# A change to a kernel

A Trainium2 kernel in Tile. Each change is traced through the code before it is run; then its result is given, and at the end why.

## The kernel

This version passes the check below.

~~~python
from bisect import bisect
from contextlib import ExitStack
import concourse.bass as bass
import concourse.tile as tile
from concourse import mybir
from concourse.masks import make_identity
from concourse._compat import with_exitstack
F32 = mybir.dt.float32
BF16 = mybir.dt.bfloat16
FP8 = mybir.dt.float8e3
I32 = mybir.dt.int32
U32 = mybir.dt.uint32
U16 = mybir.dt.uint16
U8 = mybir.dt.uint8
SIZES = {F32: 4, I32: 4, U32: 4, BF16: 2, U16: 2, FP8: 1, U8: 1}
AF = mybir.ActivationFunctionType
ALU = mybir.AluOpType
AX = mybir.AxisListType
P = 128
N_TOK, TOK_D = 32, 300
N_MH, EMB = 20, 64
ROW = EMB + 1
D1, D2, D3 = 1024, 512, 256
TOK_GROUP = 2
TOK_LAG = 3
TOK_BUFS = 6
HOT_BUFS = 2
LEAD = 0.7
LANES = 8
WAKE = 27
EARLY = 3
BLOCK = 256
LAYER_TILES = 4
TWOS, ONES = 8, 4
SLOTS = 2 * LAYER_TILES
FRONT_STEPS = 24
FRONT_PACE = 2.0
TILE_STEPS = 10.4
TILE_STEPS_SUMS = 8.5
TILE_STEPS_LAST = 9.0
STORE_LAG = 2
H2_CHUNKS = (0, 1, 2, 4)
HALF = P // 2
UPPER = 256.0
COUNT = 64.0
N_SMALL = 3 * N_MH + 4
ONEHOT = 6
SPLIT = 7
PART = 3 * SPLIT
STEPS = -(-HALF // ONEHOT)
TABLE_PACE = 1.5
LAYER_TIME = 2.5
SMALL = ("e1", "o4", "e2", "e3", "o1", "o2", "o3")
WIDE_IN_FRONT = ("mh1", "mh3", "oh2", "oh4")
COLUMN = {f: k * ROW for k, f in enumerate(("e1", "e2", "e3", "o1", "o2", "o3", "o4"))}
TOK_AT = 7 * ROW
WIDE_AT = COLUMN["o4"]
G_COLS = TOK_AT + TOK_D
IDX_MH = N_TOK
IDX_COLS = N_TOK + N_SMALL
class Instruction:
    __slots__ = ("emit", "sequencer", "stream", "tick", "waits", "known", "signals", "value", "batch")
    def __init__(self, emit, sequencer, stream):
        self.emit, self.sequencer, self.stream = emit, sequencer, stream
        self.signals = False
        self.batch = [self]
    def knows(self, stream):
        return self.tick if stream == self.stream else self.known.get(stream, 0)
class Queue:
    def __init__(self, program, name, engine):
        self.program, self.name, self.engine = program, name, engine
    def __getattr__(self, method):
        def record(*args, **operands):
            aps = [x for x in args if isinstance(x, bass.AP)]
            named = {k: x for k, x in operands.items() if isinstance(x, bass.AP)}
            outs = [named.pop("out")] if "out" in named else [aps.pop(0)]
            call = getattr(self.engine, method)
            return self.program.record(
                lambda: call(*args, **operands), self.name, self.name, aps + list(named.values()), outs
            )
        return record
class Program:
    def __init__(self, tc):
        self.tc, self.nc = tc, tc.nc
        self.engines = {
            "PE": self.nc.tensor,
            "DVE": self.nc.vector,
            "ACT": self.nc.scalar,
            "POOL": self.nc.gpsimd,
            "SP": self.nc.sync,
        }
        self.tensor, self.vector, self.scalar, self.gpsimd = (
            Queue(self, name, self.engines[name]) for name in ("PE", "DVE", "ACT", "POOL")
        )
        self.streams, self.in_order, self.ticks, self.members = {}, [], [], []
        for name in ("PE", "DVE", "ACT", "POOL"):
            self.stream(name, True)
        self.known = {name: {} for name in self.engines}
        self.accesses, self.program = {}, []
        self.lanes = 0
        self.taken = {}
        self.work, self.borders = [0], []
    def stream(self, name, in_order=False):
        if name not in self.streams:
            self.streams[name] = len(self.in_order)
            self.in_order.append(in_order)
            self.ticks.append(0)
            self.members.append([])
        return self.streams[name]
    @staticmethod
    def region(ap):
        size = SIZES[ap.dtype]
        pitch = size_of(ap.tensor)
        at = int(ap.offset) * size
        p0, b0 = divmod(at, pitch)
        dims = [(int(step), int(n)) for step, n in ap.ap]
        span = sum((n - 1) * abs(step) for step, n in dims[1:])
        stripe = (0, 0, 0)
        free = [(step, n) for step, n in dims[1:] if n > 1]
        if len(free) > 1 and all(step > 0 for step, _ in free):
            outer = max(free)
            width = 1 + sum((n - 1) * step for step, n in free if (step, n) != outer)
            at = b0 % (outer[0] * size)
            if at + width * size <= outer[0] * size:
                stripe = (outer[0] * size, at, at + width * size)
        return p0, p0 + dims[0][1], b0, b0 + (span + 1) * size, stripe
    @staticmethod
    def apart(one, other):
        return one[0] == other[0] > 0 and (one[2] <= other[1] or other[2] <= one[1])
    @staticmethod
    def covers(one, other):
        return not one[0] or one[0] == other[0] and one[1] <= other[1] and other[2] <= one[2]
    def record(self, emit, sequencer, stream, reads, writes, clear=(), batch=None):
        ins = Instruction(emit, sequencer, self.stream(stream))
        if batch is not None:
            batch.append(ins)
            ins.batch = batch
        needed = {}
        def need(other):
            other = other.batch[-1]
            if other.batch is ins.batch:
                return
            if other.stream == ins.stream and stream == "PE":
                return
            best = needed.get(other.stream)
            if best is None or best.tick < other.tick:
                needed[other.stream] = other
        regions = [(self.region(ap), ap.tensor.name, False) for ap in reads if on_chip(ap)]
        regions += [(self.region(ap), ap.tensor.name, True) for ap in writes if on_chip(ap)]
        for (p0, p1, b0, b1, one), name, write in regions:
            for (q0, q1, c0, c1, two, wrote, _), other in self.accesses.get(name, {}).items():
                if (write or wrote) and p0 < q1 and q0 < p1 and b0 < c1 and c0 < b1:
                    if not self.apart(one, two):
                        need(other)
            if name in self.taken and not write and sequencer != "PE":
                banks, bank = self.taken.pop(name)
                banks.free.append(bank)
        for other in clear:
            need(other)
        known = self.known[sequencer]
        waits = [o for s, o in needed.items() if known.get(s, 0) < o.tick]
        waits = [
            o
            for o in waits
            if not any(d is not o and d.knows(o.stream) >= o.tick for d in waits)
        ]
        if waits:
            known = dict(known)
            for o in waits:
                for s, tick in o.known.items():
                    if known.get(s, 0) < tick:
                        known[s] = tick
                known[o.stream] = max(known.get(o.stream, 0), o.tick)
                o.signals = True
            self.known[sequencer] = known
        ins.waits = waits
        self.ticks[ins.stream] += 1
        ins.tick = self.ticks[ins.stream]
        ins.known = known
        self.members[ins.stream].append(ins)
        if stream == "PE":
            columns = columns_of(writes[0])
            passes = 4 if all(ap.dtype == F32 for ap in reads) else 1
            self.work.append(self.work[-1] + columns * passes)
        for region, name, write in regions:
            p0, p1, b0, b1, stripe = region
            held = self.accesses.setdefault(name, {})
            if write:
                for key in [
                    k
                    for k in held
                    if p0 <= k[0] and k[1] <= p1 and b0 <= k[2] and k[3] <= b1
                    and self.covers(stripe, k[4])
                ]:
                    if held[key] is not ins:
                        del held[key]
        for region, name, write in regions:
            self.accesses[name][(*region, write, ins.stream)] = ins
        self.program.append(ins)
        return ins
    def dma(self, queue, lane=None, **operands):
        name = "SP" if queue is self.nc.sync else "ACT"
        clear = ()
        if lane is None:
            lane = f"lane{self.lanes % LANES}"
            self.lanes += 1
            before = self.members[self.stream(lane)]
            clear = before[-1:]
        out, in_ = operands["out"], operands["in_"]
        return self.record(lambda: queue.dma_start(**operands), name, lane, [in_], [out], clear)
    def step_begins(self):
        self.borders.append(self.work[-1])
    def matmul_at(self, step):
        k = int(step)
        if not 1 <= k < len(self.borders):
            return ()
        begin = self.borders[k]
        length = (self.borders[k + 1] if k + 1 < len(self.borders) else 2 * begin - self.borders[k - 1]) - begin
        place = bisect(self.work, begin + (step - k) * length) - 1
        members = self.members[self.stream("PE")]
        return (members[min(max(place, 1), len(members)) - 1],)
    def gather(self, lane, out, table, index, batch, buffer, clear=()):
        def emit():
            return self.nc.gpsimd.indirect_dma_start(
                out=out,
                out_offset=None,
                in_=table,
                in_offset=bass.IndirectOffsetOnAxis(ap=index, axis=0),
            )
        ins = self.record(emit, "POOL", lane, [index], [out if batch else buffer], clear, batch)
        ins.waits.sort(key=lambda o: o not in clear)
        return ins
    def emit(self, last):
        semaphores = {}
        counts = [0] * len(self.in_order)
        def semaphore(s):
            if s not in semaphores:
                name = next(n for n, k in self.streams.items() if k == s)
                semaphores[s] = self.tc.alloc_semaphore(f"sem_{name}")
            return semaphores[s]
        for s, ordered in enumerate(self.in_order):
            if any(not ordered or i.signals for i in self.members[s]):
                semaphore(s)
        def wait(engine, waits):
            for k in range(0, len(waits), 2):
                ins = engine.wait_ge(semaphore(waits[k].stream), waits[k].value)
                for o in waits[k + 1 : k + 2]:
                    ins.wait_op(semaphore(o.stream), o.value, "sem-ge")
        with self.tc.tile_critical():
            for ins in self.program:
                engine, waits = self.engines[ins.sequencer], ins.waits
                wait(engine, waits[1:])
                made = ins.emit()
                for o in waits[:1]:
                    made.wait_op(semaphore(o.stream), o.value, "sem-ge")
                s = ins.stream
                if not self.in_order[s]:
                    counts[s] += 16
                    made.then_inc(semaphore(s), 16)
                elif ins.signals:
                    counts[s] += 1
                    made.then_inc(semaphore(s), 1)
                ins.value = counts[s]
                assert counts[s] < 32768
            wait(self.engines["SP"], last)
def columns_of(ap):
    n = 1
    for _, size in list(ap.ap)[1:]:
        n *= int(size)
    return n
def size_of(tensor):
    n = 1
    for d in list(tensor.shape)[1:]:
        n *= int(d)
    return n * SIZES[tensor.dtype]
def on_chip(ap):
    return ap.space in (bass.MemoryType.SB, bass.MemoryType.PSUM)
class Banks:
    def __init__(self, program, pool, shape, name, bufs):
        self.program = program
        self.free = [
            pool.tile(shape, F32, name=f"{name}{k}", tag=f"{name}{k}") for k in range(bufs)
        ]
    def next(self):
        if not self.free:
            self.flush()
        bank = self.free.pop(0)
        self.program.taken[bank.tensor.name] = (self, bank)
        return bank
class Ring:
    def __init__(self, pool, shape, dtype, name, bufs):
        self.all = [
            pool.tile(shape, dtype, name=f"{name}{k}", tag=f"{name}{k}") for k in range(bufs)
        ]
        self.used = 0
    def next(self):
        self.used += 1
        return self.all[(self.used - 1) % len(self.all)]
    @property
    def slot(self):
        return (self.used - 1) % len(self.all)
@with_exitstack
def kernel_body(
    ctx: ExitStack,
    tc: tile.TileContext,
    idx: bass.AP,
    word: bass.AP,
    mh1: bass.AP,
    mh2: bass.AP,
    mh3: bass.AP,
    oh1: bass.AP,
    oh2: bass.AP,
    oh3: bass.AP,
    oh4: bass.AP,
    w1: bass.AP,
    b1: bass.AP,
    w2: bass.AP,
    b2: bass.AP,
    w3: bass.AP,
    b3: bass.AP,
    wd: bass.AP,
    bd: bass.AP,
    out: bass.AP,
):
    nc = tc.nc
    B = out.shape[0]
    NSUB, N = BLOCK // P, LAYER_TILES * P
    M1, M2, M3 = D1 // P, D2 // P, D3 // P
    NK = 6
    tables = {"e1": mh1, "o4": oh4, "e2": mh2, "e3": mh3, "o1": oh1, "o2": oh2, "o3": oh3}
    slices, n_h = {}, 0
    for f in SMALL:
        n = -(-tables[f].shape[0] // P)
        slices[f] = (n_h, n_h + n)
        n_h += n
    program = Program(tc)
    core, nc = nc, program
    pool = ctx.enter_context(tc.tile_pool(name="sbuf", bufs=1))
    psum = ctx.enter_context(tc.tile_pool(name="psum", bufs=1, space=bass.MemoryType.PSUM))
    def tile_of(shape, dtype, name):
        return pool.tile(shape, dtype, name=name, tag=name)
    tokp = Ring(pool, [P, TOK_GROUP * TOK_D], F32, "tok_rows", TOK_BUFS)
    idxp = Ring(pool, [P, NSUB, N_TOK], I32, "it", 4)
    ix_tile = tile_of([P, 2, N_SMALL], I32, "ix")
    low_tile = tile_of([P, max(2 * N_SMALL, n_h)], I32, "low")
    keys_tile = tile_of([P, max(4 * N_SMALL, n_h)], BF16, "keys")
    scp = Ring(pool, [P, P, 2, 2], BF16, "sc", 2)
    ohp = Ring(pool, [P, 2 * ONEHOT, n_h], BF16, "hot", HOT_BUFS)
    cp = Ring(pool, [P, n_h, HALF], U16, "cnt", 2)
    gp = Ring(pool, [P, G_COLS], F32, "g", 3)
    wp = Ring(pool, [P, 1], F32, "wide", 2)
    x_ring = tile_of([P, SLOTS, NK, P], F32, "x")
    shared = {
        "even": x_ring.rearrange("p s k c -> p (s k c)")[:, (SLOTS - 2) * NK * P :],
        "odd": tile_of([P, max(M1 * N, PART * ROW)], F32, "odd"),
    }
    ps_h = Banks(program, psum, [P, 512], "ph", 2)
    ps_c = Banks(program, psum, [P, 2, 512], "pc", 2)
    pg_tile = psum.tile([P, 512], F32, name="pg", tag="pg")
    own = psum.tile([P, 512], F32, name="own", tag="own")
    chunk_rows = [
        [(0, 300, 428)],
        [(0, 428, 556)],
        [(0, 556, 684)],
        [(1, 684, 748), (1 + EMB, 0, TOK_D - 2 * P)],
        [(0, TOK_D - 2 * P, TOK_D - P)],
        [(0, TOK_D - P, TOK_D)],
    ]
    chunk_k = [max(at + b - a for at, a, b in rows) for rows in chunk_rows]
    chunk_at = [1, 1 + 2 * ROW, 1 + 4 * ROW, WIDE_AT, G_COLS - 2 * P, G_COLS - P]
    N_EARLY = 3
    def sync_dma(**operands):
        return program.dma(core.sync, **operands)
    ident = tile_of([P, P], F32, "ident")
    make_identity(nc, ident)
    ident_bf = tile_of([P, P], BF16, "ident_bf")
    nc.vector.tensor_copy(ident_bf, ident)
    scale = tile_of([P, NK], F32, "scale")
    nc.vector.memset(scale, 1.0)
    nc.vector.memset(scale[:, 0:1], 1.0 / N_MH)
    nc.vector.memset(scale[0:EMB, 1:2], 1.0 / N_MH)
    nc.vector.memset(scale[:, 4:6], 1.0 / N_TOK)
    nc.vector.tensor_reduce(scale[:, 3:4], ident[:, 0 : 1 + EMB], AX.X, ALU.add)
    nc.vector.tensor_scalar(
        scale[:, 3:4], scale[:, 3:4], 1.0 - 1.0 / N_TOK, 1.0 / N_TOK, op0=ALU.mult, op1=ALU.add
    )
    tok_sum = own[:, 128 : 128 + TOK_D]
    iota_i = low_tile[:, 0:n_h]
    nc.gpsimd.iota(iota_i, pattern=[[1, n_h]], base=0, channel_multiplier=0)
    iota_s = keys_tile[:, 0:n_h]
    nc.vector.tensor_copy(iota_s, iota_i)
    nc.vector.tensor_copy(own[:, 0 : n_h // 2], iota_s.bitcast(F32))
    iota = own[:, 0 : n_h // 2].bitcast(BF16)
    first = tile_of([P, 1, N_SMALL], I32, "first")
    lookups = [("e1", N_MH), ("e2", N_MH), ("e3", N_MH), ("o1", 1), ("o2", 1), ("o3", 1), ("o4", 1)]
    at = 0
    for f, n in lookups:
        nc.vector.memset(first[:, :, at : at + n], slices[f][0])
        at += n
    terms = tile_of([P, n_h, 3 * ROW], BF16, "terms")
    early_use = gp.all[-1]
    minus_count = early_use[:, 0 : P // 2].bitcast(BF16)
    nc.vector.tensor_single_scalar(minus_count, ident, -1.0 / COUNT, op=ALU.mult)
    zeros = early_use[:, P // 2 : P // 2 + ROW]
    nc.vector.memset(zeros, 0.0)
    def load_tables(part0, tag):
        raw = shared[tag][:, 0 : PART * ROW].rearrange("p (h d) -> p h d", d=ROW)
        for f in SMALL:
            table, (h0, h1) = tables[f], slices[f]
            full, rest = divmod(table.shape[0], P)
            a, b = max(h0, part0), min(h0 + full, part0 + PART)
            if a < b:
                sync_dma(
                    out=raw[:, a - part0 : b - part0, :],
                    in_=table[(a - h0) * P : (b - h0) * P, :].rearrange("(h p) d -> p h d", p=P),
                )
            if rest and part0 <= h0 + full < part0 + PART:
                sync_dma(out=raw[rest:P, h0 + full - part0, :], in_=zeros[rest:P, :])
                sync_dma(out=raw[0:rest, h0 + full - part0, :], in_=table[full * P :, :])
        return raw
    def convert_tables():
        tags = ("even", "odd")
        parts = range(0, n_h, PART)
        raws = [load_tables(parts[k], tags[k]) for k in range(2)]
        yield
        pieces = []
        for k, part0 in enumerate(parts):
            for at in range(part0, min(part0 + PART, n_h), SPLIT):
                pieces.append((k, at, min(at + SPLIT, part0 + PART, n_h)))
        def term(p, c):
            _, a, b = pieces[p]
            return terms[:, a:b, c * ROW : (c + 1) * ROW]
        def rows(p):
            k, a, b = pieces[p]
            return raws[k][:, a - parts[k] : b - parts[k], :]
        def make(p, c):
            if c == 0:
                nc.scalar.activation(term(p, 0), rows(p), AF.Copy, scale=COUNT)
                return
            _, a, b = pieces[p]
            left = ps_h.next()[:, 0 : (b - a) * ROW].rearrange("p (h d) -> p h d", d=ROW)
            nc.tensor.matmul(left, ident, rows(p), start=True, stop=False)
            for k in range(c):
                nc.tensor.matmul(left, minus_count, term(p, k), start=False, stop=(k == c - 1))
            nc.scalar.activation(term(p, c), left, AF.Copy, scale=COUNT)
        for step in range(len(pieces) + 2):
            for c in (2, 1, 0):
                if 0 <= step - c < len(pieces):
                    make(step - c, c)
            k, _, b = pieces[min(max(step - 2, 0), len(pieces) - 1)]
            if step >= 2 and b in parts and k + 2 < len(parts):
                raws.append(load_tables(parts[k + 2], tags[k % 2]))
            yield 1
    w1_sb = tile_of([P, NK, D1], F32, "w1_sb")
    w2_sb = tile_of([P, M1, D2], F32, "w2_sb")
    w3_sb = tile_of([P, M2, D3], F32, "w3_sb")
    wd_sb = tile_of([P, M3], F32, "wd_sb")
    b1_sb = tile_of([P, M1], F32, "b1_sb")
    b2_sb = tile_of([P, M2], F32, "b2_sb")
    b3_sb = tile_of([P, M3], F32, "b3_sb")
    bd_sb = tile_of([1, 1], F32, "bd_sb")
    def load_weights():
        nc.vector.memset(w1_sb[0:1, 3, :], 0.0)
        for k, rows in enumerate(chunk_rows):
            for at, a, b in rows:
                sync_dma(out=w1_sb[at : at + b - a, k, :], in_=w1[a:b, :])
        sync_dma(out=w2_sb, in_=w2.rearrange("(k p) m -> p k m", p=P))
        sync_dma(out=w3_sb, in_=w3.rearrange("(k p) m -> p k m", p=P))
        for sb, dram in ((wd_sb, wd), (b1_sb, b1), (b2_sb, b2), (b3_sb, b3), (bd_sb, bd)):
            sync_dma(out=sb, in_=dram)
    g_of = {}
    def features(t):
        if t not in g_of:
            g_of[t] = gp.next()
        return g_of[t]
    tiles_all = B // P
    n_groups = N_TOK // TOK_GROUP
    n_all = B // P * n_groups + TOK_LAG
    summed = set()
    token_indices = {}
    def add_up(t, q, rows):
        a, b = rows
        if q == 0:
            nc.vector.tensor_add(tok_sum, a, b)
        else:
            nc.vector.tensor_add(tok_sum, tok_sum, a)
            to = tok_sum
            if q == n_groups - 1:
                to = features(t)[:, TOK_AT:G_COLS]
                summed.add(t)
            nc.vector.tensor_add(to, tok_sum, b)
    def tokens():
        under_way = []
        for n in range(n_all):
            if n < n_all - TOK_LAG:
                t, q = divmod(n, n_groups)
                it = token_indices[t // NSUB][:, t % NSUB, :].bitcast(U32)
                tok_rows, batch = tokp.next(), []
                rows = []
                for r in range(TOK_GROUP):
                    j = q * TOK_GROUP + r
                    rows.append(tok_rows[:, r * TOK_D : (r + 1) * TOK_D])
                    at = (n + (r + 0.5) / TOK_GROUP - front) / pace + FRONT_STEPS
                    clear = program.matmul_at(at - LEAD) if n >= front else ()
                    program.gather(
                        f"gather{tokp.slot}", rows[-1], word, it[:, j : j + 1], batch, tok_rows, clear
                    )
                under_way.append((t, q, rows))
            if n >= TOK_LAG:
                add_up(*under_way.pop(0))
            yield 1
    def load_indices(blk):
        b0 = blk * BLOCK
        it = idxp.next()
        sync_dma(
            out=it, in_=idx[b0 : b0 + BLOCK, 0:N_TOK].rearrange("(s p) c -> p s c", p=P)
        )
        ix = ix_tile
        sync_dma(
            out=ix, in_=idx[b0 : b0 + BLOCK, IDX_MH:IDX_COLS].rearrange("(p f) c -> p f c", f=2)
        )
        token_indices[blk] = it
        return ix
    def lookup_keys(ix):
        low = low_tile[:, 0 : 2 * N_SMALL].rearrange("p (w c) -> p w c", w=2)
        nc.vector.tensor_single_scalar(low, ix, P - 1, op=ALU.bitwise_and)
        nc.vector.tensor_single_scalar(ix, ix, 7, op=ALU.logical_shift_right)
        keys = keys_tile[:, 0 : 4 * N_SMALL].rearrange("p (w c) -> p w c", w=2)
        view = keys.rearrange("p w (f c) -> p w f c", f=2)
        nc.vector.tensor_copy(view[:, 0], low)
        nc.vector.tensor_add(view[:, 1], ix, first.to_broadcast([P, 2, N_SMALL]))
        return keys
    def key_columns(keys):
        two = ps_c.next()
        pk = two[:, 0, 0:P].bitcast(BF16).rearrange("p (w c) -> p w c", w=2)
        for w in range(2):
            nc.tensor.transpose(pk[:, w, :], keys[:, w, :], ident_bf)
        sc = scp.next()
        def evict():
            nc.vector.tensor_copy(
                sc.rearrange("p c w d -> p w c d"), pk.unsqueeze(3).to_broadcast([P, 2, P, 2])
            )
        return sc, evict
    def one_hots(sc, s, i):
        b = i * ONEHOT
        rows = min(ONEHOT, HALF - b)
        hot = ohp.next()
        shape = [P, 2 * rows, n_h // 2, 2]
        at = s * HALF + b
        nc.vector.tensor_tensor(
            hot[:, 0 : 2 * rows, :].rearrange("p i (n d) -> p i n d", d=2),
            iota.rearrange("p (n d) -> p n d", d=2).unsqueeze(1).to_broadcast(shape),
            sc[:, at : at + rows].rearrange("p b w d -> p (b w) d").unsqueeze(2).to_broadcast(shape),
            ALU.is_equal,
        )
        upper = hot.rearrange("p (k w) n -> p k w n", w=2)[HALF:P, 0:rows, 0, 0:P]
        nc.scalar.activation(upper, upper, AF.Copy, scale=UPPER)
        return hot
    def counts(cnt, hot, i):
        b = i * ONEHOT
        rows = min(ONEHOT, HALF - b)
        n = rows // 2
        pc = ps_c.next()
        for k in range(rows):
            at = k % n * n_h
            nc.tensor.matmul(
                pc[:, k // n, at : at + n_h], hot[:, 2 * k, 0:P], hot[:, 2 * k + 1, :], start=True, stop=True
            )
        nc.scalar.activation(
            cnt[:, :, b : b + rows].rearrange("l h (g k) -> l h g k", g=2),
            pc[:, :, 0 : n * n_h].rearrange("l g (k h) -> l h g k", h=n_h),
            AF.Copy,
        )
    def field_columns(g, pair):
        a, b = COLUMN[pair[0]], COLUMN[pair[-1]]
        by_field = g[:, 0:TOK_AT].rearrange("p (f d) -> p f d", d=ROW)
        return by_field[:, a // ROW : b // ROW + 1 : max((b - a) // ROW, 1)]
    def small_sums(t, cnt):
        by_slice = cnt.bitcast(FP8)
        for i in (0, 2, 4, 6):
            pair = SMALL[i : i + 2]
            n = len(pair)
            pg = pg_tile[:, 0 : 2 * 3 * ROW].rearrange("p (f d) -> p f d", f=2)
            def evict(pair=pair, n=n, pg=pg):
                nc.vector.tensor_reduce(
                    field_columns(features(t), pair),
                    pg[:, 0:n, :].rearrange("p f (c d) -> p f d c", c=3),
                    AX.X,
                    ALU.add,
                )
            for j, f in enumerate(pair):
                h0, h1 = slices[f]
                for h in range(h0, h1):
                    nc.tensor.matmul(
                        pg[:, j, :], by_slice[:, h, :], terms[:, h, :], start=(h == h0), stop=(h == h1 - 1)
                    )
                    yield evict if f == pair[-1] and h == h1 - 1 else None
    def wide_term(g):
        wide = wp.next()
        nc.vector.tensor_reduce(
            wide,
            g[:, 2 * ROW - 1 : 8 * ROW - 1].rearrange("p (c d) -> p c d", d=2 * ROW)[:, :, 0:2],
            AX.XY,
            ALU.add,
        )
        nc.vector.tensor_add(g[:, WIDE_AT : WIDE_AT + 1], wide, g[:, 0:1])
    class Block:
        def __init__(self, first, n):
            self.first, self.n, self.missing = first, n * P, NK * n
            at = first % SLOTS
            self.x = x_ring[:, at : at + n]
        def transpose(self, t, ks):
            at = t - self.first
            g = features(t)
            n = 3
            banks = len(ks) // n
            if banks > 1:
                two = ps_c.next()
            else:
                two = ps_h.next()[:, 0 : n * P].unsqueeze(1)
            pt = two[:, :, 0 : n * P].rearrange("p a (c b) -> p a c b", c=n)
            for j, k in enumerate(ks):
                c = chunk_at[k]
                nc.tensor.transpose(pt[:, j // n, j % n, :], g[:, c : c + P], ident)
            self.missing -= len(ks)
            def evict():
                nc.vector.tensor_tensor(
                    self.x[:, at, ks[0] : ks[-1] + 1, :].rearrange("p (a c) b -> p a c b", a=banks),
                    pt,
                    scale[:, ks[0] : ks[-1] + 1]
                    .rearrange("p (a c) -> p a c", a=banks)
                    .unsqueeze(3)
                    .to_broadcast([P, banks, n, P]),
                    ALU.mult,
                )
            return evict
        def chunk(self, k):
            return self.x[: chunk_k[k], :, k, :]
        def wide(self):
            return self.x[0:1, :, 3, :]
    def early_part(block):
        part = []
        for pair in range(2):
            two = ps_c.next()
            part += [two[:, 0, :], two[:, 1, :]]
        part.append(pg_tile)
        for m, to in enumerate(part):
            for k in range(N_EARLY):
                nc.tensor.matmul(
                    to[:, 0 : block.n],
                    w1_sb[: chunk_k[k], k, m * P : (m + 1) * P],
                    block.chunk(k)[:, 0],
                    start=(k == 0),
                    stop=False,
                )
        return part
    pending, rows_out, stores = [], [], []
    def flush_rows():
        while rows_out:
            rows_out.pop(0)()
    def flush_stores(all_of_them=False):
        for entry in list(stores):
            entry[0] -= 1
            if all_of_them or entry[0] < 0:
                stores.remove(entry)
                entry[1]()
    def flush_outputs():
        while pending:
            pending.pop(0)()
    ps_h.flush = flush_outputs
    def N_of(src):
        return src.shape[-1] * (src.shape[1] if len(src.shape) == 3 else 1)
    def layer(dst, weights, bias, srcs, n_out, part=None):
        n = N_of(srcs[0])
        for m in range(n_out):
            if rows_out:
                if m:
                    flush_rows()
                else:
                    flush_outputs()
            begun = part is not None and m < len(part)
            ph = part[m] if begun else ps_h.next()
            for k, src in enumerate(srcs):
                if begun and k < N_EARLY:
                    continue
                if k == len(srcs) - 1:
                    flush_outputs()
                to = ph[:, 0:n]
                if len(src.shape) == 3:
                    to = to.rearrange("p (a b) -> p a b", b=P)
                nc.tensor.matmul(
                    to,
                    weights[: src.shape[0], k, m * P : (m + 1) * P],
                    src,
                    start=(k == 0),
                    stop=(k == len(srcs) - 1),
                )
                if k < len(srcs) - 1:
                    yield 1
            def evict(m=m, ph=ph):
                to, of = dst(m), ph[:, 0:n]
                if len(to.shape) == 3:
                    of = of.rearrange("p (a b) -> p a b", b=P)
                nc.scalar.activation(to, of, AF.Relu, bias=bias[:, m : m + 1])
            pending.append(evict)
            yield 1
    def mlp(block, part=None):
        n = block.n
        odd = shared["odd"].rearrange("p (m n) -> p m n", n=N)
        def h13(m):
            return odd[:, m, 0:n]
        def h2(m):
            return block.x[:, :, H2_CHUNKS[m], :]
        yield from layer(h13, w1_sb, b1_sb, [block.chunk(k) for k in range(NK)], M1, part)
        yield from layer(h2, w2_sb, b2_sb, [h13(k) for k in range(M1)], M2)
        flush_outputs()
        yield from layer(h13, w3_sb, b3_sb, [h2(k) for k in range(M2)], M3)
        def finish():
            po = ps_h.next()
            po = po[0:1, 0:n].rearrange("o (a b) -> o a b", b=P)
            y = block.wide()
            nc.tensor.matmul(po, ident[0:1, 0:1], y, start=True, stop=False)
            for k in range(M3):
                nc.tensor.matmul(
                    po,
                    wd_sb[:, k : k + 1],
                    h13(k).rearrange("p (a b) -> p a b", b=P),
                    start=False,
                    stop=(k == M3 - 1),
                )
            nc.scalar.activation(y, po, AF.Sigmoid, bias=bd_sb)
            b0 = block.first * P
            def store():
                sync_dma(out=out[b0 : b0 + n, :].rearrange("(a b) o -> o a b", b=P), in_=y)
            stores.append([STORE_LAG, store])
        rows_out.append(finish)
    class Paced:
        def __init__(self, gen, size=1):
            self.gen, self.size, self.done = gen, size, 0
        def to(self, size):
            while self.done < size:
                work = next(self.gen, self)
                if work is self:
                    return
                self.done += (work or 0) * self.size
        def finish(self):
            for _ in self.gen:
                pass
    n_of = {f: slices[f][1] - slices[f][0] for f in SMALL}
    sizes_of_pairs = [sum(n_of[f] for f in SMALL[i : i + 2]) for i in (0, 2, 4, 6)]
    large = -(-sizes_of_pairs[1] // 7)
    early_sums = {1: sizes_of_pairs[0], 9: sizes_of_pairs[2], **{i: large for i in range(3, 8)}}
    early_sums[8] = sizes_of_pairs[1] - 6 * large
    late_sums = {2: large, 10: sizes_of_pairs[3]}
    sums_done = [0]
    for i in range(STEPS):
        sums_done.append(min(sums_done[-1] + early_sums.get(i, 0) + late_sums.get(i, 0), n_h))
    later = []
    def run_sums(gen, n, step, due):
        for _ in range(n):
            evict = next(gen, None)
            if evict:
                later.append((due, evict))
    def flush(step):
        for entry in [e for e in later if e[0] <= step]:
            later.remove(entry)
            entry[1]()
    tiles = B // P
    n_steps = tiles * STEPS + WAKE
    mlp_work = NK * M1 + M1 * M2 + M2 * M3
    sizes = [LAYER_TILES] * ((tiles - 2 * TWOS - ONES) // LAYER_TILES) + [2] * TWOS + [1] * ONES
    ends = [n for k, size in enumerate(sizes) for n in [sum(sizes[: k + 1])] * size]
    block_of = {}
    front = FRONT_STEPS * FRONT_PACE
    pace = (n_all - front) / (n_steps - FRONT_STEPS)
    def tokens_by(step):
        return min(FRONT_PACE * step, front + pace * (step - FRONT_STEPS))
    def speed(step):
        left = n_steps - step
        return 1 / (TILE_STEPS if left > WAKE else TILE_STEPS_SUMS if left > STEPS + EARLY else TILE_STEPS_LAST)
    def start(block):
        layers = Paced(mlp(block), LAYER_TIME * block.n / P)
        layers.total = mlp_work * layers.size
        return layers
    def block_for(t):
        if t not in block_of:
            n = ends[t] - t
            block = Block(t, n)
            block_of.update({t + k: block for k in range(n)})
        return block_of[t]
    ix = load_indices(0)
    toks = Paced(tokens())
    tables_on_chip = convert_tables()
    next(tables_on_chip)
    tables_on_chip = Paced(tables_on_chip)
    sc, evict = key_columns(lookup_keys(ix))
    evict()
    hot = one_hots(sc, 0, 0)
    layers, cnt, sums, waiting, complete = None, None, None, [], []
    for step in range(n_steps):
        t, i = divmod(step, STEPS)
        program.step_begins()
        s = t % NSUB
        blk = t // NSUB + 1
        more = blk * NSUB < tiles
        if i == 0:
            sums = small_sums(t - 1, cnt) if 1 <= t <= tiles else None
            if t < tiles:
                if s == 0 and t:
                    sc = next_sc
                cnt = cp.next()
        if t < tiles:
            hot_now = hot
            if more and s == 0 and i == 0:
                ix = load_indices(blk)
            if more and s == 0 and i == 8:
                next_keys = lookup_keys(ix)
            if i < STEPS - 1:
                hot = one_hots(sc, s, i + 1)
            elif t + 1 < tiles:
                hot = one_hots(next_sc if s == NSUB - 1 else sc, (s + 1) % NSUB, 0)
            flush_outputs()
            counts(cnt, hot_now, i)
            tables_on_chip.to(TABLE_PACE * (step - 2))
            if t == 1 and i == STEPS - 1:
                load_weights()
        else:
            flush_outputs()
        if sums:
            run_sums(sums, early_sums.get(i, 0), step, step)
        outputs = list(rows_out)
        if waiting and step >= waiting[0][0]:
            _, k, ks = waiting[0]
            if k in summed or ks[0] < N_EARLY and k == tiles - 1:
                waiting.pop(0)
                block = block_for(k)
                later.append((step, block.transpose(k, ks)))
                if not block.missing:
                    complete.append(block)
                    completed = step
        if complete and layers is None and step > completed:
            layers, target = start(complete.pop(0)), 0
        toks.to(tokens_by(step + 1))
        if t < tiles and more and s == 1 and i == (5 if t > 1 else 9):
            next_sc, evict = key_columns(next_keys)
            later.append((step, evict))
        ahead = 0
        if sums:
            ahead = n_h * (i + 1) / STEPS - sums_done[i + 1]
        if layers:
            target += mlp_work * LAYER_TIME * speed(step)
            layers.to(target + ahead)
            if layers.done >= layers.total:
                layers.finish()
                target -= layers.total
                layers = start(complete.pop(0)) if complete else None
        if sums:
            run_sums(sums, late_sums.get(i, 0), step, step + 1)
        flush(step)
        if outputs and rows_out[: len(outputs)] == outputs:
            flush_rows()
        flush_stores()
        if i == 0 and 2 <= t <= tiles + 1:
            wide_term(features(t - 2))
            if t - 2 < tiles - 1:
                waiting.append((step + 2, t - 2, range(NK)))
            else:
                waiting.append((step + 1, t - 2, range(N_EARLY)))
                waiting.append((step + 2, t - 2, range(N_EARLY, NK)))
        if step == n_steps - EARLY:
            part = early_part(block_of[tiles - 1])
    while complete or layers:
        if layers:
            layers.finish()
        layers = Paced(mlp(complete.pop(0))) if complete else None
    flush_outputs()
    flush_rows()
    for _, k, ks in waiting:
        block = block_for(k)
        block.transpose(k, ks)()
    Paced(mlp(block, part)).finish()
    flush_outputs()
    flush_rows()
    flush_stores(True)
    program.emit([program.members[program.stream(f"lane{k}")][-1] for k in range(LANES)])
def kernel(**inputs):
    import numpy as np
    import concourse.bacc as bacc
    from concourse.bass_utils import run_bass_kernel_spmd
    a = {k: np.asarray(v) for k, v in inputs.items()}
    def w(name):
        return a["L0_rec_" + name]
    batch = a["r_token_idx"].shape[0]
    indices = [a["r_token_idx"], a["r_mh1_idx"], a["r_mh2_idx"], a["r_mh3_idx"]]
    indices += [a[f"r_oh{i}_idx"][:, None] for i in (1, 2, 3, 4)]
    laid = {"idx": np.concatenate(indices, axis=1), "word_emb": w("word_emb")}
    for t in ("mh1", "mh2", "mh3", "oh1", "oh2", "oh3", "oh4"):
        row = [w("emb_" + t), w("wide_" + t)]
        laid[t] = np.concatenate(row[::-1] if t in WIDE_IN_FRONT else row, axis=1)
    for i in (1, 2, 3):
        laid[f"W{i}"] = w(f"W{i}")
        laid[f"b{i}"] = w(f"b{i}").reshape(-1, P).T
    laid["Wd"] = w("Wd").reshape(-1, P).T
    laid["bd"] = w("bd").reshape(1, 1)
    nc = bacc.Bacc("TRN2", target_bir_lowering=False, num_devices=1)
    arrays, args = {}, []
    for name, x in laid.items():
        x = np.ascontiguousarray(x)
        arrays[f"in_{name}_dram"] = x
        args.append(
            nc.dram_tensor(
                f"in_{name}_dram", x.shape, mybir.dt.from_np(x.dtype), kind="ExternalInput"
            ).ap()
        )
    args.append(nc.dram_tensor("out_0_dram", (batch, 1), F32, kind="ExternalOutput").ap())
    with tile.TileContext(nc) as tc:
        kernel_body(tc, *args)
    r = run_bass_kernel_spmd(nc, [arrays], core_ids=[0])
    return r.results[0]["out_0_dram"]
~~~

## The check

Each version is built for the chip and then run in the instruction-level simulator with its race detector on. The run must end, and the outputs must be finite and agree with the reference within bounds. A version can fail by a data race, a semaphore race, a deadlock, NaN or inf, wrong values, a read of memory that it has not written, or a refusal by the build. The simulator fills memory that was never written with NaN and refuses most reads of bytes that still belong to an earlier tile. Tile gives a tile its slot at its first write; tiles of one tag take their slots in the order in which the code first writes them, while other ready work may be reordered; a deadlock over slots is found when the kernel is built.

## Change 1, to the kernel above

~~~diff
--- before.py
+++ after.py
@@ -23,8 +23,8 @@
 D1, D2, D3 = 1024, 512, 256
 TOK_GROUP = 2
 TOK_LAG = 3
-TOK_BUFS = 6
-HOT_BUFS = 2
+TOK_BUFS = 5
+HOT_BUFS = 3
 LEAD = 0.7
 LANES = 8
 WAKE = 27
@@ -51,6 +51,7 @@
 TABLE_PACE = 1.5
 LAYER_TIME = 2.5
 SMALL = ("e1", "o4", "e2", "e3", "o1", "o2", "o3")
+GROUPS = (("e1", "o4"), ("e2", "e3"), ("o1", "o2", "o3"))
 WIDE_IN_FRONT = ("mh1", "mh3", "oh2", "oh4")
 COLUMN = {f: k * ROW for k, f in enumerate(("e1", "e2", "e3", "o1", "o2", "o3", "o4"))}
 TOK_AT = 7 * ROW
@@ -577,24 +578,36 @@
         return by_field[:, a // ROW : b // ROW + 1 : max((b - a) // ROW, 1)]
     def small_sums(t, cnt):
         by_slice = cnt.bitcast(FP8)
-        for i in (0, 2, 4, 6):
-            pair = SMALL[i : i + 2]
-            n = len(pair)
+        for fields in GROUPS:
+            pair = fields[:2]
             pg = pg_tile[:, 0 : 2 * 3 * ROW].rearrange("p (f d) -> p f d", f=2)
-            def evict(pair=pair, n=n, pg=pg):
+            last = pg_tile[:, 2 * 3 * ROW : 2 * 3 * ROW + ROW]
+            def evict(fields=fields, pair=pair, pg=pg, last=last):
+                g = features(t)
+                for f in fields[2:]:
+                    nc.vector.tensor_copy(g[:, COLUMN[f] : COLUMN[f] + ROW], last)
                 nc.vector.tensor_reduce(
-                    field_columns(features(t), pair),
-                    pg[:, 0:n, :].rearrange("p f (c d) -> p f d c", c=3),
+                    field_columns(g, pair),
+                    pg.rearrange("p f (c d) -> p f d c", c=3),
                     AX.X,
                     ALU.add,
                 )
+            work = []
             for j, f in enumerate(pair):
                 h0, h1 = slices[f]
                 for h in range(h0, h1):
-                    nc.tensor.matmul(
-                        pg[:, j, :], by_slice[:, h, :], terms[:, h, :], start=(h == h0), stop=(h == h1 - 1)
-                    )
-                    yield evict if f == pair[-1] and h == h1 - 1 else None
+                    work.append((pg[:, j, :], h, terms[:, h, :], h == h0, h == h1 - 1))
+            for f in fields[2:]:
+                h0, h1 = slices[f]
+                parts = [(h, c) for h in range(h0, h1) for c in range(3)]
+                for h, c in parts:
+                    part = terms[:, h, c * ROW : (c + 1) * ROW]
+                    work.append((last, h, part, (h, c) == parts[0], (h, c) == parts[-1]))
+            left = len(work)
+            for to, h, rows, begin, end in work:
+                nc.tensor.matmul(to, by_slice[:, h, :], rows, start=begin, stop=end)
+                left -= 1
+                yield None if left else evict
     def wide_term(g):
         wide = wp.next()
         nc.vector.tensor_reduce(
@@ -747,14 +760,14 @@
             for _ in self.gen:
                 pass
     n_of = {f: slices[f][1] - slices[f][0] for f in SMALL}
-    sizes_of_pairs = [sum(n_of[f] for f in SMALL[i : i + 2]) for i in (0, 2, 4, 6)]
-    large = -(-sizes_of_pairs[1] // 7)
-    early_sums = {1: sizes_of_pairs[0], 9: sizes_of_pairs[2], **{i: large for i in range(3, 8)}}
-    early_sums[8] = sizes_of_pairs[1] - 6 * large
-    late_sums = {2: large, 10: sizes_of_pairs[3]}
+    n_sums = [sum(n_of[f] for f in fields[:2]) + 3 * sum(n_of[f] for f in fields[2:]) for fields in GROUPS]
+    large = -(-n_sums[1] // 7)
+    early_sums = {1: n_sums[0], **{i: large for i in range(3, 8)}, 10: n_sums[2]}
+    early_sums[8] = n_sums[1] - 6 * large
+    late_sums = {2: large}
     sums_done = [0]
     for i in range(STEPS):
-        sums_done.append(min(sums_done[-1] + early_sums.get(i, 0) + late_sums.get(i, 0), n_h))
+        sums_done.append(sums_done[-1] + early_sums.get(i, 0) + late_sums.get(i, 0))
     later = []
     def run_sums(gen, n, step, due):
         for _ in range(n):
@@ -846,7 +859,7 @@
             later.append((step, evict))
         ahead = 0
         if sums:
-            ahead = n_h * (i + 1) / STEPS - sums_done[i + 1]
+            ahead = sums_done[-1] * (i + 1) / STEPS - sums_done[i + 1]
         if layers:
             target += mlp_work * LAYER_TIME * speed(step)
             layers.to(target + ahead)
~~~

### Trace

1. The hunks in order.
- `TOK_BUFS` 6 to 5, `HOT_BUFS` 2 to 3: ring sizes of `tok_rows` and `hot` in the SBUF pool, one fewer `gather` lane semaphore.
- `GROUPS`: three groups of fields in place of four pairs.
- `small_sums`: new slice `last` of `pg_tile`, columns 390 to 455; `o3` accumulates three 65-column terms per slice there; a new `tensor_copy` into `g`.
- `n_sums`, `early_sums`, `late_sums`, `sums_done`: the third group runs early at `i == 10`.
- `ahead`: pacing only.

2. SBUF growth. A `tok_rows` tile is 600 × 4 = 2400 bytes. A `hot` tile is 12 × n_h × 2 bytes. The table shapes are not printed, but n_h is bounded. `counts` writes `pc[:, k // n, at : at + n_h]` with n = 3, so 3 × n_h ≤ 512, and `own[:, 0 : n_h // 2]` stays below column 128. `upper` slices `0:P` of the last dimension, so n_h ≥ 128. Also `hot[:, 2*k, 0:P]` needs 128 columns. So `hot` is 3072 to 4080 bytes, and the net growth is 672 to 1680 bytes.

3. Is that growth small against what is free? Sum of the passing version, per partition, in bytes, for n_h = h:
- `tok_rows` 6 × 2400 = 14400; `it` 4 × 256 = 1024; `ix` 512; `low` 4 × h; `keys` 512.
- `sc` 2 × 1024 = 2048; `hot` 2 × 24h; `cnt` 2 × 128h; `g` 3 × 755 × 4 = 9060, padded 3 × 3040 = 9120; `wide` 2 × 32 = 64.
- `x` 8 × 6 × 128 × 4 = 24576; `odd` 4096 × 4 = 16384.
- `ident` 512, `ident_bf` 256, `scale` 32, `first` 256, `terms` 390h.
- `w1_sb` 24576, `w2_sb` 16384, `w3_sb` 4096, five small tiles 160.
The fixed part is 14400 + 1024 + 512 + 512 + 2048 + 9120 + 64 + 24576 + 16384 + 1056 + 45056 + 160 = 114912. The part in h is 4 + 48 + 256 + 390 = 698h.

4. The Trainium skill, page "SBUF — State Buffer", gives about 208 KiB usable, 212992 bytes. The passing version needs 698h ≤ 98080, so h ≤ 140; `n_h // 2` pairs make h even. The new version has fixed part 112512 and 722h, so it needs h ≤ 139.17. For h = 128 to 138 it fits: at 138, 112512 + 99636 = 212148, several hundred bytes spare; at 136, 210704. At h = 140 the old total is 212632 and the new one 213592, which is over. `PART = 21` and `SPLIT = 7` divide 140 by 7 exactly, but `pieces` takes a `min` with `n_h`, so they fix nothing. The table shapes that decide h are left out. The space question stays open for h = 140 only, or for smaller h if the exact limit is lower than the approximate figure.

5. Token ring of 5. At trip n the gathers write slot n mod 5, then `add_up(*under_way.pop(0))` reads trip n − 3. Slot 0 is written at n = 0, read at n = 3, rewritten at n = 5; n = 100 rewrites the slot of n = 95, read at n = 98. The first gather of a batch records `buffer` as its write, since `out if batch else buffer` sees an empty list, so `record` waits on the DVE readers. The second gather shares the batch and is issued behind that wait. Each slot has its own lane `gather{tokp.slot}`, and the next use is ordered through those readers, so two batches are never in flight on one semaphore.

6. Hot ring of 3. `one_hots` for i + 1 writes a slot other than `hot_now`. The DVE write on reuse waits on the PE and ACT accesses held in `accesses`. A third slot only widens the distance.

7. PSUM layout. `pg_tile` is one bank of 512 fp32. `pg[:, 0]` is columns 0–195, `pg[:, 1]` 195–390, `last` 390–455, within 512. Can a `start=True` break an open group? The Trainium skill, page "PSUM — Partial Sum Buffer", says the flag clears the written bits of the whole bank but not the data. In `work` the groups are sequential: `o1` start to stop, `o2`, then `o3`. Finished sums keep their data, and no open group sees a foreign start. That page also states that matmuls complete in program order.

8. Value of `o3`. Before, the three terms were summed by `tensor_reduce` over c; now Σ over (h, c) of `by_slice[:, h, :]` times `terms[:, h, c*ROW:(c+1)*ROW]` accumulates in fp32 in `last`. That is the same sum. The moving operand is bf16 with 65 columns at an offset of 130c bytes, element-aligned; `term(p, k)` already has this form. The output has 65 fp32 columns. The `tensor_copy` goes from PSUM fp32 to SBUF fp32 on DVE at `COLUMN["o3"]` = 325 to 390, one PSUM input, which is legal. Pairs (e1, o4), (e2, e3), (o1, o2) give `field_columns` rows 0 and 6, 1 and 2, 3 and 4. All seven fields are written.

9. Counts against evicts. i = 1 runs `n_sums[0]`, and its evict is flushed in the same step. i = 2 runs `large` late, i = 3..7 run 5 × `large`, and i = 8 runs the remainder `n_sums[1] - 6 * large`, an unchanged formula; the total is `n_sums[1]`, evicted at step 8. i = 10 (STEPS = 11) runs `n_sums[2]` = n(o1) + n(o2) + 3·n(o3), the length of `work`, due at `step`. `flush(step)` records the evict before the next group's matmuls at i = 1. The `yield` comes after the last matmul, with `left` = 0 handing out `evict`.

10. Bank conflict on `pg_tile`? The tracker goes by bytes, so a DVE read of `last` against a PE write of `pg` would not be ordered by overlap. The `tensor_copy` waits on the last `o3` matmul, the final PE write to the bank in the group. The `tensor_reduce` follows it. The next group's first matmul writes columns 0–195 and waits on that reduce. The same page gives the VectorE queue as strict FIFO, and the copy is queued ahead of the reduce, so its read of `last` is over when the reduce completes. Placing the copy first closes this. `early_part` writes `to[:, 0 : block.n]` = 0–128 and waits on the same reduce.

11. Moved writes of `g`. The last evict for tile t − 1 now lands at step i = 10 instead of the next i = 0, still before `wide_term(features(t - 2))`. `features` was already allocated by the i = 1 evict, so the ring order is unchanged. `cnt` is last read at i = 10, earlier in the step than before, and `terms` reads are tracked; `tables_on_chip` is paced unchanged and `o3` was read at i = 10 before as well; `o1`, `o2` move later.

12. `ahead` ends at 0 for i = 10, since `sums_done[-1]` × 11/11 − `sums_done[11]` = 0; it shifts only where layer matmuls are recorded.

13. Weighing. No race, wrong sum or unwritten read follows from the printed lines. The riskiest new access is the read of `last` in a shared bank, closed by `nc.vector.tensor_copy(..., last)` standing before the reduce. The open risk is SBUF space, a build refusal if n_h is 140; giving up one token buffer looks sized to pay for the third `hot`. The forecast is a pass.

Verdict before the run: it passes the check (chance of passing: 70 in 100).

### Result

The version passed the check. It also gave the right result on a Trainium2 chip.

## Why change 1 passed

A near version failed with a data race:

~~~text
PsumBankConflict: PSUM bank conflict (core 0): DVE READ(pg_91) and the earlier PE WRITE(pg_91) both use PSUM bank 6, partitions 0-31, and nothing orders them: the earlier instruction is PE instruction #372 and engine DVE is only synchronized with PE instructions through #369.
Prior Instruction I-1066 :  PE Matmult out=[dt.float32@pg_91_set+390:[[512, 128], [1, 65]]] in=[dt.bfloat16@terms_97_set+26845:[[26910, 128], [1, 65]], dt.float8e3@cnt0_78_set+17536:[[17664, 128], [1, 128]]] start_tensor_calc=False stop_tensor_calc=True tile_size=(128, 128) tile_position=(0, 0)  update:S[sem_PE]++1
[cut]
~~~

From that version to this one:

~~~diff
--- before.py
+++ after.py
@@ -585,4 +585,6 @@
             def evict(fields=fields, pair=pair, pg=pg, last=last):
                 g = features(t)
+                for f in fields[2:]:
+                    nc.vector.tensor_copy(g[:, COLUMN[f] : COLUMN[f] + ROW], last)
                 nc.vector.tensor_reduce(
                     field_columns(g, pair),
@@ -591,6 +593,4 @@
                     ALU.add,
                 )
-                for f in fields[2:]:
-                    nc.vector.tensor_copy(g[:, COLUMN[f] : COLUMN[f] + ROW], last)
             work = []
             for j, f in enumerate(pair):
~~~

The weakest place is `evict` in `small_sums`, where two DVE instructions read one PSUM bank. `record` orders accesses by byte overlap only, while the Trainium skill, page "PSUM — Partial Sum Buffer", says to guard PSUM by bank and quadrant, because different addresses there still collide.

The `tensor_reduce` reads columns 0 to 390, so it waits only for the last `o2` matmul. The `o3` matmuls write 390 to 455 after that. With `nc.vector.tensor_copy(g[:, COLUMN[f] : COLUMN[f] + ROW], last)` standing first, DVE has already waited for the group's final PE write when the reduce starts.

The near version put the copy after the reduce. Its message names a PE write at `pg_91_set+390`, 65 columns, `stop_tensor_calc=True`: the closing matmul into `last`. DVE was synchronized through #369, not #372, a gap of three matmuls. That fits one `o3` slice with three terms: its `terms` offset 26845 is 137 × 195 + 130, the last slice of 138, term c = 2. The part that names the reader is cut, but the copy reads the columns of `last` and so waits for #372; the DVE read synchronized only through #369 is the reduce.

In the other direction, the next group's first matmul waits on the reduce, which is queued behind the copy. Message and skill page agree. The passing version was also right on a chip.

The trace in hindsight. The forecast was right. Step 10 decided it: the copy waits for the bank's final PE write and stands before the reduce.

Step 11 holds: before the change, `SMALL[4:6]` is (`o1`, `o2`), run at i = 9, and `SMALL[6:8]` is `o3` alone, run at i = 10, so only `o1` and `o2` move later. Step 9 holds too: `SMALL[2:4]` is (`e2`, `e3`), the same fields as the second entry of `GROUPS`.

Steps 2 to 4 rested on unprinted table shapes. The message's pitch 26910 = 138 × 195 gives n_h = 138, and the build settles the space doubt.

To carry over. When a new result is packed into spare columns of a PSUM bank and waits are derived from byte overlap, check that the first read of that bank waits for the last matmul writing anywhere in it, and that the next matmul waits for the last read.
